# A change to a kernel

A Trainium2 kernel in raw Bass. Each change is traced through the code before it is run; then its result is given, and at the end why.

## The inputs

From the reference program:

~~~python
kernel_name = 'mk_seq_postln_d1_jaxref_r8_44db34'
~~~

The reference program's inputs, by name, type and shape:

~~~text
L0_attn_hidden_states: float32 [2, 1024, 512]
L0_attn_up_w: float32 [128, 512]
L0_attn_gate_w: float32 [128, 512]
L0_attn_local_point: float32 [128]
L0_attn_local_approx_output: float32 [512, 128]
L0_attn_fuse_weight: float32 [512, 128, 6]
L0_attn_discount_factor: float32 [6]
L0_attn_ffn_gate_w: float32 [1248, 512]
L0_attn_ffn_up_w: float32 [1248, 512]
L0_attn_ffn_down_w: float32 [512, 1248]
L0_ffn_c1_w: float32 [16, 512]
L0_ffn_c2_w: float32 [1792, 16]
L0_ffn_w1: float32 [1792, 512]
L0_ffn_w2t: float32 [1792, 512]
~~~

## The kernel

This version passes the check below. Parts that the changes do not touch are left out, as marked.

~~~python
from contextlib import ExitStack, contextmanager
import concourse.bass as bass
from concourse import mybir
F32 = mybir.dt.float32
F16 = mybir.dt.float16
BF16 = mybir.dt.bfloat16
I32 = mybir.dt.int32
U8 = mybir.dt.uint8
ALU = mybir.AluOpType
ACT = mybir.ActivationFunctionType
AX = mybir.AxisListType
ABSMAX = bass.bass_isa.ReduceOp.absmax
P = 128
TOKENS, H, S, G = 2048, 512, 128, 6
F1, F2, RANK, SPARSITY = 1248, 1792, 16, 32
THD, EPS = 2.5, 1e-5
KC = H // P
GT = 512
GROUPS = TOKENS // GT
TPG = GT // P
C1 = -(-F1 // P)
C2 = F2 // P
U1, U2 = C1 // 2, C2 // 2
BLOCKS = F2 // SPARSITY
COPIES = P // RANK
PICK_COLS = 448
PICKS = F2 // PICK_COLS
PB = PICK_COLS // SPARSITY
BPC = P // SPARSITY
W2_SLOT, W1_SLOT = 2 * H, 3 * H
W2_AT = 0
AUX_AT = W2_AT + C2 * W2_SLOT
AUX_WORDS = 2048
W1_AT = AUX_AT + AUX_WORDS
BIG_WORDS = W1_AT + C1 * W1_SLOT
TERMS = G + 1
RING = 3
XT_AT = W2_AT
FUSE_AT = XT_AT + 2 * KC * GT
UG_AT = FUSE_AT + (TERMS + 1) * H
TERM_AT = UG_AT + KC * 2 * S
assert TERM_AT + TERMS * GT <= W1_AT - W1_SLOT
TOP = 13
X1_SCALE = 2.0 ** 9
HID_SCALE = 2.0 ** -17
CONST_COLS = 4 + SPARSITY + P
MAX_ORDER = [("x", 0), ("t", 0), ("x", 1), ("c1", 0), ("t", 1), ("x", 2), ("t", 2), ("x", 3), ("t", 3), ("w", 0), ("w", 2)]
LOWER = 2.0 ** 34
class Steps:
    def __init__(self, engine, sem):
        self.engine, self.sem, self.base, self.n = engine, sem, 0, 0
    def did(self, instruction):
        instruction.then_inc(self.sem, 1)
        self.n += 1
    def settle(self):
        self.engine.wait_ge(self.sem, self.base + self.n)
    @contextmanager
    def loop(self, start, end, per):
        base, n = self.base, self.n
        with self.engine.Fori(start, end) as i:
            self.base, self.n = base + n + (i - start) * per, 0
            yield i
            assert self.n == per, (self.n, per)
        self.base, self.n = base, n + (end - start) * per
def program(nc, x, x_t, ug_t, point, discount, fuse_t, w1_all, c1_rep, c2_rep, w2_all, consts, out):
    ctx = ExitStack()
    with ctx:
        def sb(name, shape, dt):
            return ctx.enter_context(nc.sbuf_tensor(name, shape, dt))
        def sem(name):
            return ctx.enter_context(nc.semaphore(name))
        big = sb("big", [P, 2 * BIG_WORDS], F16)
        big16, big32 = big[:, :], big[:, :].bitcast(F32)
        rows = sb("rows", [P, GROUPS * TPG, H], F32)
        xs = sb("xs", [P, GROUPS * 2 * KC * GT], F16)
# ... lines 76 to 88 left out
        rev32 = const_sb[:, 4:4 + SPARSITY]
        ident32 = const_sb[:, 4 + SPARSITY:4 + SPARSITY + P]
        x_part, x_all = sc[:, 0:4], sc[:, 4:8]
        w_part, w_all = sc[:, 8:12], sc[:, 12:16]
# ... lines 93 to 96 left out
        spare, hid_out = sc[:, 48:52], sc[:, 52:53]
        factor = sc[:, 53:53 + G]
        c1_part, c1_all, c1_exp, c1_scale, c1_inv = [sc[:, i:i + 1] for i in range(59, 64)]
        stats = small[:, 0:24].rearrange("p (t s) -> p t s", t=TPG)
        mv = small[:, 24:32].rearrange("p (t s) -> p t s", t=TPG)
        ve, y, ya = small[:, 32:36], small[:, 36:40], small[:, 40:44]
        t_part, t_all = small[:, 0:4], small[:, 4:8]
        t_exp, t_scale, t_inv, t_in = small[:, 8:12], small[:, 12:16], small[:, 16:20], small[:, 20:24]
        f_part, f_max, f_exp, f_scale, f_inv = small[:, 24:27], small[:, 27:28], small[:, 28:29], small[:, 29:30], small[:, 30:31]
        fuse_scale = small[:, 31:31 + TERMS]
        u_max, d_max, d_two, k_two, factor_max = [small[:, i:i + 1] for i in range(38, 43)]
        def words(at, n):
            return big32[:, at:at + n]
        xt = [words(XT_AT + i * KC * GT, KC * GT) for i in range(2)]
        fuse_raw = [words(FUSE_AT + (m + 1) * H, H) for m in range(TERMS)]
        ug = words(UG_AT, KC * 2 * S)
        def fuse_part(m, part):
            at = 2 * (FUSE_AT + m * H) + part * H
            return big16[:, at:at + H]
        def term_part(m, part, a=0, n=GT):
            at = 2 * (TERM_AT + m * GT) + part * GT + a
            return big16[:, at:at + n]
        term = [work32[:, i * GT:(i + 1) * GT] for i in range(RING)]
        delta, keep, delta_keep = [work32[:, (RING + i) * GT:(RING + i + 1) * GT] for i in range(3)]
        w1_raw = words(W1_AT - W1_SLOT, C1 * W1_SLOT)
        w2_raw = words(W2_AT + W2_SLOT, C2 * W2_SLOT)
        def w1_part(s, k, part):
            at = 2 * W1_AT + k * 2 * H + part * H
            return lambda a, n: big16[:, bass.ds(s * (2 * W1_SLOT) + (at + a), n)]
        def w2_part(c, k, part):
            at = 2 * W2_AT + k * 2 * H + part * H
            return lambda a, n: big16[:, bass.ds(c * (2 * W2_SLOT) + (at + a), n)]
        def x_part16(g, part, kc, a=0, n=GT):
            return xs[:, bass.ds(g * (2 * KC * GT) + ((part * KC + kc) * GT + a), n)]
        act32 = [work32[:, j * GT:(j + 1) * GT] for j in range(2)]
        def act_part(pair, j, part, a=0, n=GT):
            return work[:, bass.ds((pair % 2) * (4 * GT) + (4 * GT + (2 * j + part) * GT + a), n)]
        def spare_x(g, a, n):
            return xs[:, g * 2 * KC * GT + a:g * 2 * KC * GT + a + n]
        c2_raw = spare_x(GROUPS - 2, 0, 2 * F2).bitcast(F32)
        c1_raw = spare_x(GROUPS - 1, 0, 2 * KC * P).bitcast(F32)
        c2_round = spare_x(GROUPS - 1, 2 * KC * P, F2).bitcast(BF16)
        a32 = AUX_AT
        x1_part = [big16[:, 2 * a32 + i * H:2 * a32 + (i + 1) * H] for i in range(2)]
        a16 = 2 * (a32 + H)
        z_rest = words(a32 + H, P)
        z_hi = big16[:, a16 + 256:a16 + 384].bitcast(BF16)
        z_mid = big16[:, a16 + 384:a16 + 512].bitcast(BF16)
        z_stack = big16[:, a16 + 512:a16 + 640].bitcast(BF16)
        hit = [big16[:, a16 + 640 + i * PICK_COLS:a16 + 640 + (i + 1) * PICK_COLS] for i in range(2)]
        rank = [big16[:, a16 + 1536 + i * PICK_COLS:a16 + 1536 + (i + 1) * PICK_COLS] for i in range(2)]
        block_max = [words(a32 + H + 1216 + i * 16, PB) for i in range(2)]
        lower16 = words(a32 + H + 1248, P // 2).bitcast(BF16)
        assert a32 + H + 1248 + P // 2 <= W1_AT
        mask_at = 2 * (W1_AT + 5 * W1_SLOT)
        mask = big16[:, mask_at:mask_at + TPG * 2 * P].bitcast(BF16)
        def bank(name):
            return ctx.enter_context(nc.psum_tensor(name, [P, 512], F32))
# ... lines 155 to 161 left out
        rows_in = [sem(f"rows_in{g}") for g in range(GROUPS)]
        w1_in = [sem("w1_in0"), sem("w1_in1")]
        w2_in = [sem("w2_in0"), sem("w2_in1")]
        out_done = sem("out_done")
        u_ready, delta_pre_ready, taylor_ready = sem("u_ready"), sem("delta_pre_ready"), sem("taylor_ready")
        term_used = sem("term_used")
        gate_ready, up_ready, down_ready = sem("gate_ready"), sem("up_ready"), sem("down_ready")
        x1t_ready, z_ready, score_ready = sem("x1t_ready"), sem("z_ready"), sem("score_ready")
        hid_ready, sparse_ready = sem("hid_ready"), sem("sparse_ready")
        factor_ready, fuse_hi, u_copied, xhi_ready = sem("factor_ready"), sem("fuse_hi"), sem("u_copied"), sem("xhi_ready")
        term_hi, c2_cast = sem("term_hi"), sem("c2_cast")
        silu_ready, act_hi = sem("silu_ready"), sem("act_hi")
        w1_hi, w2_hi = sem("w1_hi"), sem("w2_hi")
        x1_hi, x1t_copied, c1_hi = sem("x1_hi"), sem("x1t_copied"), sem("c1_hi")
        act_lo, max_ready, term_lo = sem("act_lo"), sem("max_ready"), sem("term_lo")
        vstep = sem("vstep")
        delta_ready, terms_ready, banks_added = sem("delta_ready"), sem("terms_ready"), sem("banks_added")
        u_measured, term_scaled, fuse_scaled, fuse_lo, c2_rest = [
            sem(n) for n in ("u_measured", "term_scaled", "fuse_scaled", "fuse_lo", "c2_rest")]
        max_part, x_scaled, w_scaled, xlo_ready = sem("max_part"), sem("x_scaled"), sem("w_scaled"), sem("xlo_ready")
        w1_lo, w2_lo, swiglu_ready = sem("w1_lo"), sem("w2_lo"), sem("swiglu_ready")
        x1_ready, x1_lo, z_stacked, score_used = sem("x1_ready"), sem("x1_lo"), sem("z_stacked"), sem("score_used")
        c1_scaled, c1_lo = sem("c1_scaled"), sem("c1_lo")
        f_scaled, t_scaled = sem("f_scaled"), sem("t_scaled")
        c2_stacked, mask_ready, rows_out = sem("c2_stacked"), sem("mask_ready"), sem("rows_out")
        W2_UNIT, W2_FIRST = 6, 2
        W1_PLAN = ((0, 2), (2, 4), (4, 6), (6, 10))
        N1 = GROUPS * C1
        def added(phase, g, t):
            return TPG * (1 + GROUPS * phase) + TPG * g + (t + 1)
        act_passed, vector_passed, tensor_passed = sem("act_passed"), sem("vector_passed"), sem("tensor_passed")
        FUSE_LOADS = ((0, 2), (2, 4), (4, TERMS))
        def u_bank(g):
            return (pa, pick_a)[g % 2]
        def delta_bank(g):
            return (pb, pick_b)[g % 2]
        def apart(engine, passed):
            engine.sem_inc(passed, 1)
        block = ctx.enter_context(nc.Block())
        @block.sync
        def _(sp):
            for kc in range(KC):
                sp.dma_start(ug[:, kc * 2 * S:(kc + 1) * 2 * S], ug_t[:, kc * 2 * S:(kc + 1) * 2 * S]).then_inc(first_in[kc], 16)
                sp.dma_start(xt[0][:, kc * GT:(kc + 1) * GT], x_t[:, kc, 0:GT]).then_inc(first_in[kc], 16)
            def load_xt(g):
                sp.dma_start(xt[g % 2].rearrange("p (k t) -> p k t", k=KC),
                             x_t[:, :, g * GT:(g + 1) * GT]).then_inc(xt_in[g % 2], 16)
            def load_rows(g):
                sp.dma_start(rows[:, g * TPG:(g + 1) * TPG, :],
                             x[g * GT:(g + 1) * GT, :].rearrange("(t p) m -> p t m", p=P)).then_inc(rows_in[g], 16)
            for dst, src in ((point_sb[:, :], point), (disc_sb[:, :], discount)):
                sp.dma_start(dst, src).then_inc(vectors_in, 16)
            for i, (m0, m1) in enumerate(FUSE_LOADS):
                sp.dma_start(words(FUSE_AT + (m0 + 1) * H, (m1 - m0) * H), fuse_t[:, m0 * H:m1 * H]).then_inc(fuse_in[i], 16)
            load_xt(1)
            for dst, src in ((const_sb[:, :], consts), (c1_raw, c1_rep)):
                sp.dma_start(dst, src).then_inc(small_in, 16)
            sp.dma_start(c2_raw, c2_rep).then_inc(c2_in, 16)
            load_rows(0)
            half = C1 // 2 * W1_SLOT
            def load_w1(i):
                sp.dma_start(w1_raw[:, i * half:(i + 1) * half], w1_all[:, i * half:(i + 1) * half]).then_inc(w1_in[i], 16)
# ... lines 224 to 232 left out
            sp.wait_ge(xlo_ready, GROUPS)
            half = C2 // 2 * W2_SLOT
            for i in range(2):
                if i:
                    sp.wait_ge(w1_lo, 3 * C1)
                sp.dma_start(w2_raw[:, i * half:(i + 1) * half], w2_all[:, i * half:(i + 1) * half]).then_inc(w2_in[i], 16)
            for g in range(GROUPS - 1):
                sp.wait_ge(rows_out, TPG * (g + 1))
# ... lines 241 to 248 left out
        def _(pe):
            def split_product(dst, weights, g, stop=True):
                apart(pe, tensor_passed)
                for kc in range(KC):
                    for wp, xp in ((0, 0), (0, 1), (1, 0)):
                        mm = nc.tensor.matmul(dst[:, :], weights(wp)(kc * P, P), x_part16(g, xp, kc),
                                              start=(kc == 0 and wp == xp), stop=(stop and kc == KC - 1 and wp == 1))
                return mm
            def second_product(pair, j, weights, first, last, done=None, free=None):
                for t in range(TPG):
                    if free is not None:
                        pe.wait_ge(banks_added, free(t))
                    if t == 0 or free is not None:
                        apart(pe, tensor_passed)
                    for ap, wp in ((0, 0), (0, 1), (1, 0)):
                        mm = nc.tensor.matmul(acc[t][:, :], act_part(pair, j, ap, t * P, P), weights(wp)(0, H),
                                              start=(first and ap == wp), stop=(last and ap == 1))
                    if done is not None:
                        mm.then_inc(done, 1)
# ... lines 268 to 301 left out
            def transposes(tile, dst, free):
                pe.wait_ge(x1_lo, tile + 1)
                pe.wait_ge(score_used, free)
                for part in range(2):
                    for kc in range(KC):
                        mm = nc.tensor.transpose(dst[:, :].bitcast(F16)[:, part * H + kc * P:part * H + (kc + 1) * P],
                                                 x1_part[part][:, kc * P:(kc + 1) * P], ident16[:, :])
                mm.then_inc(x1t_ready, 1)
            def z_product(tile, g, t, dst, free):
                pe.wait_ge(score_used, free)
                pe.wait_ge(x1t_copied, tile + 1)
                for kc in range(KC):
                    for wp, xp in ((0, 0), (0, 1), (1, 0)):
                        mm = nc.tensor.matmul(dst[:, 0:P], c1_parts[:, (wp * KC + kc) * P:(wp * KC + kc + 1) * P],
                                              x_part16(g, xp, kc, t * P, P),
                                              start=(kc == 0 and wp == xp), stop=(kc == KC - 1 and wp == 1))
                mm.then_inc(z_ready, 1)
            def scores(tile, k, dst):
                pe.wait_ge(z_stacked, tile + 1)
                nc.tensor.matmul(dst[:, 0:PICK_COLS], z_stack, c2_stack[:, k * PICK_COLS:(k + 1) * PICK_COLS],
                                 start=True, stop=True).then_inc(score_ready, 1)
            def unit1(g, u, tile=None, start=False):
                for j in range(2):
                    n = g * C1 + u * 2 + j
                    s = (C1 - 1 - j) - u * 2
                    if not (start and j == 0):
                        pe.wait_ge(silu_ready, n)
                    split_product(pa, lambda part: w1_part(s, 0, part), g).then_inc(gate_ready, 1)
                    if tile is not None:
                        if j == 1:
                            pe.wait_ge(score_used, tile * PICKS + (PICKS + 1))
                        scores(tile, 2 * j, pick_a)
                    if not (start and j == 0):
                        pe.wait_ge(swiglu_ready, n)
                    split_product(pb, lambda part: w1_part(s, 1, part), g).then_inc(up_ready, 1)
                    if tile is not None:
                        if j == 1:
                            pe.wait_ge(score_used, tile * PICKS + (PICKS + 2))
                        scores(tile, 2 * j + 1, pick_b)
            def down(g, u, kind, tile=None):
                before = g * U1 + u - 1
                for j in range(2):
                    m = before * 2 + j
                    slot = (C1 - 1 - j) - (u - 1) * 2 if kind != "last" else 1 - j
                    pe.wait_ge(act_lo, m + 1)
                    first, last = kind == "first" and j == 0, kind == "last" and j == 1
# ... lines 348 to 355 left out
            def group1(g):
                def t(u):
                    return (g - 1) * TPG + (u - 1)
                unit1(g, 1)
                down(g, 1, "first", t(1))
                with pe.Fori(2, U1) as u:
                    unit1(g, u, t(u - 1))
                    down(g, u, "middle", t(u))
# ... lines 364 to 366 left out
            for u in range(U1):
                pe.wait_ge(w1_lo, 3 * 2 * (u + 1))
                unit1(0, u, start=(u == 0))
                if u == 1:
# ... lines 371 to 383 left out
            def second2(g, u, kind, after_first):
                before = g * U2 + u - 1
                for j in range(2):
                    c = (u - 1) * 2 + j if kind != "last" else C2 - 2 + j
                    pe.wait_ge(act_lo, N1 + before * 2 + j + 1)
                    first, last = kind == "first" and j == 0, kind == "last" and j == 1
                    second_product(before + GROUPS * U1, j, lambda part: w2_part(c, 1, part), first, last,
                                   done=sparse_ready if last else None,
                                   free=(lambda t: added(2, g - 1, t)) if first else None)
                    if j == 0:
                        after_first()
            def hidden(dst, c, g, unit, j):
                apart(pe, tensor_passed)
                split_product(dst, lambda part: w2_part(c, 0, part), g, stop=False)
                if j == 0:
                    pe.wait_ge(mask_ready, unit + 1)
                for t in range(TPG):
                    mm = nc.tensor.matmul(dst[:, t * P:(t + 1) * P], mask[:, (t * 2 + j) * P:(t * 2 + j + 1) * P],
                                          lower16, start=False, stop=(t == TPG - 1))
                mm.then_inc(hid_ready, 1)
            def unit2(g, u, after_first, after_hidden, after_third, kind, start=False, by_tile=False):
                for j, dst in enumerate((pa, pb)):
                    n = g * C2 + u * 2 + j
                    if not start:
                        pe.wait_ge(act_hi, N1 + n - 1)
                    hidden(dst, u * 2 + j, g, g * U2 + u, j)
                    (after_first, after_hidden)[j]()
                if kind == "phase 1":
                    before = GROUPS * U1 - 1
                    for j in range(2):
                        pe.wait_ge(act_lo, before * 2 + j + 1)
                        second_product(before, j, lambda part: w1_part(1 - j, 2, part), False, j == 1,
                                       done=down_ready if j else None)
                        if j == 0:
                            after_third()
                    return
                second2(g, u, kind, after_third)
            pe.wait_ge(w2_lo, 2 * C2 + 2)
            pe.wait_ge(silu_ready, N1)
            pe.wait_ge(swiglu_ready, N1)
            def none():
                pass
            def s(tile, k):
                def go():
                    if k >= 2:
                        pe.wait_ge(score_used, tile * PICKS + (PICKS + k - 1))
                    scores(tile, k, pick_bank[k % 2])
                return go
            tile = (GROUPS - 1) * TPG - 1
            def first_two():
                s(tile, 0)()
                s(tile, 1)()
            unit2(0, 0, first_two, s(tile, 2), s(tile, 3), "phase 1", start=True)
            def z2(tile):
                return lambda: z_product(tile, GROUPS - 1, tile - (GROUPS - 1) * TPG, pick_b, tile * PICKS + 4)
            with pe.Fori(0, 2) as g:
                for i in range(2):
                    tile = g * 2 + ((GROUPS - 1) * TPG + i)
                    if i == 0:
                        unit2(g, 1, none, none, none, "first")
                        transposes(tile, pick_a, tile * PICKS + 3)
                    unit2(g, 3 * i + 2, z2(tile), none, s(tile, 0), "middle")
                    unit2(g, 3 * i + 3, s(tile, 1), none, s(tile, 2), "middle")
# ... lines 447 to 459 left out
            for t in range(TPG):
                for j in range(2):
                    for ap, wp in ((0, 0), (0, 1), (1, 0)):
                        mm = nc.tensor.matmul(acc[t][:, :], act_part(before + GROUPS * U1, j, ap, t * P, P),
                                              w2_part(C2 - 2 + j, 1, wp)(0, H), start=False, stop=(j == 1 and ap == 1))
                mm.then_inc(sparse_ready, 1)
        @block.scalar
        def _(act):
            act.wait_ge(vectors_in, 16 * 2)
            act.activation(factor, disc_sb[:, :], ACT.Exp, scale=-1.0).then_inc(factor_ready, 1)
            def fuse_high(m):
                if m:
                    act.wait_ge(fuse_lo, m)
                act.activation(fuse_part(m, 0), fuse_raw[m], ACT.Copy, scale=fuse_scale[:, m:m + 1]).then_inc(fuse_hi, 1)
            def x_hi(g, i):
                act.wait_ge(x_scaled, g + 1)
                act.activation(xs[:, bass.ds(g * (2 * KC * GT), KC * GT)], xt[i], ACT.Copy,
                               scale=x_scale[:, bass.ds(g, 1)]).then_inc(xhi_ready, 1)
            def terms_high(g):
                act.wait_ge(u_ready, g + 1)
# ... lines 480 to 483 left out
                for m in range(TERMS):
# ... lines 485 to 496 left out
                    if g == 1 and m == 1:
                        x_hi(1, 1)
            def w1_high(d0, d1):
                for d in range(d0, d1):
                    s = C1 - 1 - d
                    for k in range(3):
                        if d:
                            act.wait_ge(w1_lo, 3 * (d - 1) + k + 1)
                        act.activation(w1_part(s, k, 0)(0, H), w1_raw[:, s * W1_SLOT + k * H:s * W1_SLOT + (k + 1) * H],
                                       ACT.Copy, scale=w_scale[:, 0:1]).then_inc(w1_hi, 1)
            act.wait_ge(fuse_scaled, 1)
            terms_high(0)
            x_hi(0, 0)
            terms_high(1)
            act.wait_ge(c1_scaled, 1)
            act.activation(c1_parts[:, 0:KC * P], c1_raw, ACT.Copy, scale=c1_scale).then_inc(c1_hi, 1)
            act.wait_ge(c2_in, 16)
            act.activation(c2_round, c2_raw, ACT.Copy).then_inc(c2_cast, 1)
            act.wait_ge(c2_rest, 1)
            act.activation(c2_round, c2_raw, ACT.Copy).then_inc(c2_cast, 1)
            terms_high(2)
            act.wait_ge(c2_stacked, 1)
            x_hi(2, 0)
            terms_high(3)
            x_hi(3, 1)
            act.wait_ge(w_scaled, 1)
            w1_high(*W1_PLAN[0])
            def swiglu(g, u, start=False, tile=None, weights=None):
                pair = g * U1 + u
                for j in range(2):
                    n = g * C1 + u * 2 + j
                    act.wait_ge(gate_ready, n + 1)
                    if not start:
                        act.wait_ge(act_lo, n - 1)
                    apart(act, act_passed)
                    act.activation(act32[j], pa[:, :], ACT.Silu, scale=gate_out[:, bass.ds(g, 1)]).then_inc(silu_ready, 1)
                    if weights is not None and j == 1:
                        w2_high(weights + 1, weights + 2)
                    act.wait_ge(swiglu_ready, n + 1)
                    apart(act, act_passed)
                    act.activation(act_part(pair, j, 0), act32[j], ACT.Copy).then_inc(act_hi, 1)
                    if weights is not None and j == 0:
                        w2_high(weights, weights + 1)
                    if tile is not None:
                        if j == 0:
                            x1_high(tile)
                        else:
                            x1t_copy(g - 1, u - 1, pick_a)
                if weights is not None:
                    w2_high(weights + W2_FIRST, W2_UNIT if weights == 0 else C2)
            def x1_high(tile):
                act.wait_ge(x1_ready, tile + 1)
                apart(act, act_passed)
                act.activation(x1_part[0], rows[:, bass.ds(tile, 1), :].rearrange("p a m -> p (a m)"), ACT.Copy,
                               scale=X1_SCALE).then_inc(x1_hi, 1)
            def x1t_copy(g, t, src):
                act.wait_ge(x1t_ready, g * TPG + (t + 1))
                apart(act, act_passed)
                dst = xs[:, bass.ds(g * (2 * KC * GT), 2 * KC * GT)].rearrange("p (k t) -> p k t", k=2 * KC)
                act.activation(dst[:, :, bass.ds(t * P, P)], src[:, :].bitcast(F16).rearrange("p (k t) -> p k t", k=2 * KC),
                               ACT.Copy).then_inc(x1t_copied, 1)
            def w2_high(c0, c1):
                act.wait_ge(w_scaled, 2)
                with act.Fori(c0, c1) as c:
                    for k in range(2):
                        act.wait_ge(w2_lo, c * 2 + (k + 1))
                        apart(act, act_passed)
                        act.activation(w2_part(c, k, 0)(0, H), big32[:, bass.ds(c * W2_SLOT + (W2_AT + W2_SLOT + k * H), H)],
                                       ACT.Copy, scale=w_scale[:, 1:2]).then_inc(w2_hi, 1)
            for u in range(U1):
                if u < 2:
                    w1_high(*W1_PLAN[1 + 2 * u])
                swiglu(0, u, start=(u == 0), weights=0 if u == U1 - 1 else None)
                if u == 0:
                    w1_high(*W1_PLAN[2])
            swiglu(1, 0, weights=W2_UNIT)
            act.wait_ge(w2_lo, 2 * C2 + 2)
            with act.Fori(1, GROUPS - 1) as g:
                with act.Fori(1, U1) as u:
                    swiglu(g, u, tile=g * TPG + u - (TPG + 1))
                swiglu(g + 1, 0)
            with act.Fori(1, U1) as u:
                swiglu(GROUPS - 1, u, tile=u + (GROUPS - 1) * TPG - (TPG + 1))
            def hidden(g, u, t=None):
                for j in range(2):
                    n = g * C2 + u * 2 + j
                    act.wait_ge(hid_ready, n + 1)
                    act.wait_ge(act_lo, N1 + n - 1)
                    apart(act, act_passed)
                    act.activation(act32[j], (pa, pb)[j][:, :], ACT.Relu, scale=HID_SCALE)
                    act.activation(act_part(GROUPS * U1 + g * U2 + u, j, 0), (pa, pb)[j][:, :], ACT.Relu,
                                   scale=HID_SCALE).then_inc(act_hi, 1)
                if t is not None:
                    x1_high(t + (GROUPS - 1) * TPG)
                    x1t_copy(GROUPS - 1, t, pick_a)
            with act.Fori(0, 2) as g:
                hidden(g, 0)
                for i in range(2):
                    hidden(g, 3 * i + 1, g * 2 + i)
                    hidden(g, 3 * i + 2)
                    hidden(g, 3 * i + 3)
            with act.Fori(2, GROUPS) as g:
# ... lines 599 to 602 left out
            def reduce_max(i):
                what, col = MAX_ORDER[i]
                part, whole = {"x": (x_part, x_all), "t": (t_part, t_all), "w": (w_part, w_all), "c1": (c1_part, c1_all)}[what]
                pool.wait_ge(max_part, i + 1)
                nc.gpsimd.partition_all_reduce(whole[:, col:col + 1], part[:, col:col + 1], P, ABSMAX).then_inc(max_ready, 1)
            def low(pair, j, n):
                pool.wait_ge(act_hi, n + 1)
                nc.gpsimd.tensor_tensor(act_part(pair, j, 1), act32[j], act_part(pair, j, 0), ALU.subtract).then_inc(act_lo, 1)
            def terms_low(g):
                for m in range(TERMS):
                    n = g * TERMS + m
                    pool.wait_ge(term_hi, n + 1)
                    nc.gpsimd.tensor_tensor(term_part(m, 1), term[n % RING], term_part(m, 0), ALU.subtract).then_inc(term_lo, 1)
            for i in range(len(MAX_ORDER) - 1):
                reduce_max(i)
                if MAX_ORDER[i][0] == "t":
                    terms_low(MAX_ORDER[i][1])
            with pool.Fori(0, 3) as u:
                for j in range(2):
                    low(u, j, u * 2 + j)
            reduce_max(len(MAX_ORDER) - 1)
            with pool.Fori(3, GROUPS * (U1 + U2)) as u:
                for j in range(2):
                    low(u, j, u * 2 + j)
        @block.vector
        def _(dve):
            v = nc.vector
            steps = Steps(dve, vstep)
            step, settle = steps.did, steps.settle
            dve.sem_inc(banks_added, TPG)
            dve.sem_inc(score_used, PICKS)
            dve.sem_inc(w2_lo, 2)
            def power_scales(m, e, s, inv, signal):
                m, e, s, inv = (a.bitcast(I32) for a in (m, e, s, inv))
                step(v.tensor_scalar(e, m, 0x7F800000, None, ALU.bitwise_and))
                settle()
                step(v.tensor_scalar(e, e, float((127 - 40) << 23), float((127 + 40) << 23), ALU.max, ALU.min))
                settle()
                step(v.tensor_scalar(inv, e, float(-(TOP << 23)), None, ALU.add))
                v.tensor_scalar(s, e, -1.0, float((254 + TOP) << 23), ALU.mult, ALU.add).then_inc(signal, 1)
            def take_tile(tile, t, scalar):
                r = rows[:, bass.ds(tile, 1), :].rearrange("p a m -> p (a m)")
                v.scalar_tensor_tensor(out=r, in0=acc[t][:, :], scalar=scalar, in1=r,
                                       op0=ALU.mult, op1=ALU.add).then_inc(banks_added, 1)
            def small_constants():
                dve.wait_ge(small_in, 16 * 2)
                step(v.tensor_copy(ident16[:, :], ident32))
                step(v.tensor_copy(rev16[:, :], rev32))
            def rest_c2():
                dve.wait_ge(c2_cast, 1)
                v.scalar_tensor_tensor(out=c2_raw, in0=c2_round, scalar=c2_later, in1=c2_raw,
                                       op0=ALU.mult, op1=ALU.add).then_inc(c2_rest, 1)
            def stack_c2():
                dve.wait_ge(c2_cast, 2)
                v.scalar_tensor_tensor(out=c2_stack[:, :], in0=c2_round, scalar=c2_last, in1=c2_raw,
                                       op0=ALU.mult, op1=ALU.add).then_inc(c2_stacked, 1)
            def w1_max(i):
                dve.wait_ge(w1_in[i // 3], 16)
                at = (i // 3 * 5 + i % 3 * 2) * W1_SLOT
                n = (1 if i % 3 == 2 else 2) * W1_SLOT
                step(v.tensor_reduce(w1_part_max[:, i:i + 1], w1_raw[:, at:at + n], axis=AX.X, op=ALU.max,
                                     apply_absolute_value=True))
            def w1_low(d0, d1):
                for d in range(d0, d1):
                    s = C1 - 1 - d
                    for k in range(3):
                        dve.wait_ge(w1_hi, 3 * d + k + 1)
                        v.scalar_tensor_tensor(out=w1_part(s, k, 1)(0, H), in0=w1_raw[:, s * W1_SLOT + k * H:s * W1_SLOT + (k + 1) * H],
                                               scalar=w_scale[:, 0:1], in1=w1_part(s, k, 0)(0, H),
                                               op0=ALU.mult, op1=ALU.subtract).then_inc(w1_lo, 1)
            def scale_phase1():
                dve.wait_ge(max_ready, MAX_ORDER.index(("w", 0)) + 1)
                power_scales(w_all[:, 0:1], w_exp[:, 0:1], w_scale[:, 0:1], w_inv[:, 0:1], w_scaled)
            def scale_phase1_sums():
                dve.wait_ge(w_scaled, 1)
                dve.wait_ge(x_scaled, GROUPS)
                settle()
                step(v.tensor_scalar(gate_out, x_inv, w_inv[:, 0:1], None, ALU.mult))
                step(v.tensor_scalar(up_out, x_scale, w_scale[:, 0:1], 2.0 ** -59, ALU.mult, ALU.mult))
                settle()
                step(v.scalar_tensor_tensor(out=spare, in0=gate_out, scalar=2.0 ** 59, in1=gate_out, op0=ALU.mult, op1=ALU.mult))
                settle()
                step(v.tensor_scalar(down_out, spare, w_inv[:, 0:1], None, ALU.mult))
                settle()
            def fuse_max(i):
                m0, m1 = FUSE_LOADS[i]
                dve.wait_ge(fuse_in[i], 16)
                step(v.tensor_reduce(f_part[:, i:i + 1], words(FUSE_AT + (m0 + 1) * H, (m1 - m0) * H), axis=AX.X, op=ALU.max,
                                     apply_absolute_value=True))
            def scale_fuse():
# ... lines 693 to 703 left out
            def x_max(g):
                if g == 0:
                    for kc in range(KC):
                        dve.wait_ge(first_in[kc], 32)
                else:
                    dve.wait_ge(xt_in[g % 2], 16 * ((g + 1) // 2))
                v.tensor_reduce(x_part[:, g:g + 1], xt[g % 2], axis=AX.X, op=ALU.max,
                                apply_absolute_value=True).then_inc(max_part, 1)
            def measure(g):
                dve.wait_ge(u_ready, g + 1)
                step(v.tensor_reduce(u_max, u_bank(g)[:, :], axis=AX.X, op=ALU.max, apply_absolute_value=True))
                dve.wait_ge(vectors_in, 16 * 2)
                dve.wait_ge(delta_pre_ready, g + 1)
                v.tensor_scalar(delta, delta_bank(g)[:, :], point_sb[:, 0:1], None, ALU.subtract).then_inc(delta_ready, 1)
                dve.wait_ge(delta_ready, g + 1)
                step(v.tensor_reduce(d_max, delta, axis=AX.X, op=ALU.max, apply_absolute_value=True))
# ... lines 720 to 732 left out
            def scale_terms(g):
                dve.wait_ge(max_ready, MAX_ORDER.index(("t", g)) + 1)
                power_scales(t_all[:, g:g + 1], t_exp[:, g:g + 1], t_scale[:, g:g + 1], t_inv[:, g:g + 1], t_scaled)
                dve.wait_ge(t_scaled, g + 1)
                v.tensor_tensor(t_in[:, g:g + 1], t_scale[:, g:g + 1], f_inv, ALU.mult).then_inc(term_scaled, 1)
            def keep_delta():
                step(v.scalar_tensor_tensor(out=keep, in0=delta, scalar=-THD, in1=delta, op0=ALU.is_ge, op1=ALU.mult))
                settle()
                step(v.scalar_tensor_tensor(out=delta_keep, in0=delta, scalar=THD, in1=keep, op0=ALU.is_le, op1=ALU.mult))
# ... lines 742 to 760 left out
            def between_terms(g, m):
                if g == 1:
                    if m == 1:
                        take_taylor(0)
                    elif m == 2:
                        x_low(1)
                    elif m == 3:
                        scale_c1()
# ... lines 769 to 784 left out
            def fuse_low(m):
                dve.wait_ge(fuse_hi, m + 1)
                v.scalar_tensor_tensor(out=fuse_part(m, 1), in0=fuse_raw[m], scalar=fuse_scale[:, m:m + 1], in1=fuse_part(m, 0),
                                       op0=ALU.mult, op1=ALU.subtract).then_inc(fuse_lo, 1)
            def x_low(g):
                dve.wait_ge(xhi_ready, g + 1)
                lo = xs[:, ((g * 2 + 1) * KC) * GT:((g * 2 + 2) * KC) * GT]
                hi = xs[:, (g * 2 * KC) * GT:((g * 2 + 1) * KC) * GT]
                v.scalar_tensor_tensor(out=lo, in0=xt[g % 2], scalar=x_scale[:, g:g + 1], in1=hi,
                                       op0=ALU.mult, op1=ALU.subtract).then_inc(xlo_ready, 1)
            def scale_c1():
                dve.wait_ge(max_ready, MAX_ORDER.index(("c1", 0)) + 1)
                power_scales(c1_all, c1_exp, c1_scale, c1_inv, c1_scaled)
            def low_c1():
                dve.wait_ge(c1_hi, 1)
                v.scalar_tensor_tensor(out=c1_parts[:, KC * P:2 * KC * P], in0=c1_raw, scalar=c1_scale,
                                       in1=c1_parts[:, 0:KC * P], op0=ALU.mult, op1=ALU.subtract).then_inc(c1_lo, 1)
            def take_taylor(g):
                dve.wait_ge(rows_in[g], 16)
                for t in range(TPG):
                    dve.wait_ge(taylor_ready, g * TPG + t + 1)
                    take_tile(g * TPG + t, t, t_inv[:, g:g + 1])
            for g in range(GROUPS):
                if g == 1:
                    x_low(0)
                x_max(g)
                if g == 0:
# ... lines 812 to 828 left out
            scale_phase1_sums()
            w1_low(*W1_PLAN[0])
            take_taylor(GROUPS - 1)
            def swiglu(g, u, j):
                n = g * C1 + u * 2 + j
                dve.wait_ge(up_ready, n + 1)
                dve.wait_ge(silu_ready, n + 1)
                v.scalar_tensor_tensor(out=act32[j], in0=pb[:, :], scalar=up_out[:, bass.ds(g, 1)], in1=act32[j],
                                       op0=ALU.mult, op1=ALU.mult).then_inc(swiglu_ready, 1)
            def row(g, t):
                return rows[:, bass.ds(g * TPG + t, 1), :].rearrange("p a m -> p (a m)")
            def take(g, ready, scalar, tiles=range(TPG)):
                for t in tiles:
                    dve.wait_ge(ready, g * TPG + (t + 1))
                    take_tile(g * TPG + t, t, scalar)
            def moments(g, phase, tiles=range(TPG)):
                for t in tiles:
                    dve.wait_ge(banks_added, added(phase, g, t))
                    apart(dve, vector_passed)
                    step(v.bn_stats(stats[:, t, :], row(g, t)))
                settle()
                apart(dve, vector_passed)
                for t in tiles:
                    step(v.bn_aggr(mv[:, t, :], stats[:, t, :]))
# ... lines 853 to 872 left out
            NEWTON = 3
            NORM_STEPS = 2 * TPG + 3 + 3 * NEWTON
            def x1_low(tile):
                dve.wait_ge(x1_hi, tile + 1)
                v.scalar_tensor_tensor(out=x1_part[1], in0=rows[:, bass.ds(tile, 1), :].rearrange("p a m -> p (a m)"),
                                       scalar=X1_SCALE, in1=x1_part[0], op0=ALU.mult, op1=ALU.subtract).then_inc(x1_lo, 1)
            def stack_z(tile, src):
                dve.wait_ge(z_ready, tile + 1)
                z = src[:, 0:P]
                step(v.tensor_copy(z_hi, z))
                settle()
                step(v.scalar_tensor_tensor(out=z_rest, in0=z_hi, scalar=z_later, in1=z, op0=ALU.mult, op1=ALU.add))
                settle()
                step(v.tensor_copy(z_mid, z_rest))
                settle()
                v.scalar_tensor_tensor(out=z_stack, in0=z_mid, scalar=z_last, in1=z_rest,
                                       op0=ALU.mult, op1=ALU.add).then_inc(z_stacked, 1)
            Z_STEPS, PICK_STEPS = 3, 3
            def pick(tile, k, src):
                q = tile * PICKS + k
                b = k % 2
                s = src[:, 0:PICK_COLS].rearrange("p (b j) -> p b j", j=SPARSITY)
                h = hit[b].rearrange("p (b j) -> p b j", j=SPARSITY)
                r = rank[b].rearrange("p (b j) -> p b j", j=SPARSITY)
                dve.wait_ge(score_ready, q + 1)
                step(v.tensor_reduce(block_max[b], s, axis=AX.X, op=ALU.max))
                settle()
                v.tensor_tensor(h, s, block_max[b].unsqueeze(2).broadcast_to([P, PB, SPARSITY]), ALU.is_equal).then_inc(score_used, 1)
                dve.wait_ge(score_used, PICKS + q + 1)
                step(v.tensor_tensor(r, h, rev16[:, :].unsqueeze(1).broadcast_to([P, PB, SPARSITY]), ALU.mult))
                settle()
                step(v.tensor_reduce(winner[:, bass.ds(tile, 1), k * PB:(k + 1) * PB].rearrange("p a b -> p (a b)"), r,
                                     axis=AX.X, op=ALU.max))
            def w2_low(c0, c1):
                dve.wait_ge(w_scaled, 2)
                with dve.Fori(c0, c1) as c:
                    for k in range(2):
                        dve.wait_ge(w2_hi, c * 2 + (k + 1))
                        v.scalar_tensor_tensor(out=w2_part(c, k, 1)(0, H), in0=big32[:, bass.ds(c * W2_SLOT + (W2_AT + W2_SLOT + k * H), H)],
                                               scalar=w_scale[:, 1:2], in1=w2_part(c, k, 0)(0, H),
                                               op0=ALU.mult, op1=ALU.subtract).then_inc(w2_lo, 1)
            def w2_max(i):
                dve.wait_ge(w2_in[i // 2], 16)
                quarter = C2 * W2_SLOT // 4
                step(v.tensor_reduce(x_part[:, i:i + 1], w2_raw[:, i * quarter:(i + 1) * quarter], axis=AX.X,
                                     op=ALU.max, apply_absolute_value=True))
            def scale_phase2():
                settle()
                v.tensor_reduce(w_part[:, 2:3], x_part, axis=AX.X, op=ALU.max).then_inc(max_part, 1)
                dve.wait_ge(max_ready, len(MAX_ORDER))
                power_scales(w_all[:, 2:3], w_exp[:, 1:2], w_scale[:, 1:2], w_inv[:, 1:2], w_scaled)
                settle()
                dve.wait_ge(w_scaled, 2)
                step(v.scalar_tensor_tensor(out=hid_out, in0=w_inv[:, 1:2], scalar=2.0 ** 8, in1=w_inv[:, 1:2],
                                            op0=ALU.mult, op1=ALU.mult))
            for u in range(U1):
                if u < 2:
                    w1_low(*W1_PLAN[1 + 2 * u])
                swiglu(0, u, 0)
                if u in (2, 3):
                    w2_max(2 * u - 4)
                if u == U1 - 1:
                    w2_low(0, W2_FIRST)
                swiglu(0, u, 1)
                if u == 0:
                    w1_low(*W1_PLAN[2])
                    x_low(2)
                    x_low(3)
                if u in (2, 3):
                    w2_max(2 * u - 3)
                if u == 3:
                    dve.wait_ge(w1_lo, 3 * C1)
                    step(v.tensor_scalar(lower16, ident32, -LOWER, None, ALU.mult))
                    scale_phase2()
                if u == U1 - 1:
                    w2_low(W2_FIRST, W2_UNIT)
            swiglu(1, 0, 0)
            w2_low(W2_UNIT, W2_UNIT + W2_FIRST)
            swiglu(1, 0, 1)
            w2_low(W2_UNIT + W2_FIRST, C2)
            def unit1(g, u, tile, nxt=None):
                stack_z(tile, pick_b)
                pick(tile, 0, pick_a)
                swiglu(g, u, 0)
                pick(tile, 1, pick_b)
                if nxt is not None:
                    x1_low(nxt)
                pick(tile, 2, pick_a)
                swiglu(g, u, 1)
                pick(tile, 3, pick_b)
            TILE_STEPS = Z_STEPS + PICKS * PICK_STEPS
            def group1(g):
                moments(g - 1, 1)
                swiglu(g, 1, 0)
                normalise(g - 1, x1_ready)
                swiglu(g, 1, 1)
                x1_low(g * TPG - TPG)
                with steps.loop(2, U1, TILE_STEPS) as u:
                    unit1(g, u, (g - 1) * TPG + (u - 2), (g - 1) * TPG + (u - 1))
            dve.wait_ge(w2_lo, 2 * C2 + 2)
            take(0, down_ready, down_out[:, 0:1])
            with steps.loop(1, GROUPS - 1, NORM_STEPS + TPG * TILE_STEPS) as g:
                group1(g)
                unit1(g + 1, 0, g * TPG - 1)
                take(g, down_ready, down_out[:, bass.ds(g, 1)])
            group1(GROUPS - 1)
            def make_mask(g, u):
                if not (isinstance(g, int) and isinstance(u, int) and g == u == 0):
                    dve.wait_ge(hid_ready, (g * U2 + u) * 2)
                shape = [P, TPG, 2 * BPC, SPARSITY]
                v.tensor_tensor(mask.rearrange("p (t b j) -> p t b j", t=TPG, b=2 * BPC),
                                rev16[:, :].unsqueeze(1).unsqueeze(1).broadcast_to(shape),
                                winner[:, bass.ds(g * TPG, TPG), bass.ds(u * (2 * BPC), 2 * BPC)].unsqueeze(3).broadcast_to(shape),
                                ALU.not_equal).then_inc(mask_ready, 1)
            tile = (GROUPS - 1) * TPG - 1
            settle()
            dve.wait_ge(up_ready, N1)
            make_mask(0, 0)
            stack_z(tile, pick_b)
            for k in range(PICKS):
                pick(tile, k, pick_bank[k % 2])
            take(GROUPS - 1, down_ready, down_out[:, GROUPS - 1:GROUPS])
            def picked_units(g, norm):
                for i in range(2):
                    tile = g * 2 + ((GROUPS - 1) * TPG + i)
# ... lines 998 to 1012 left out
            def norm_phase1():
                moments(GROUPS - 1, 1)
                normalise(GROUPS - 1, x1_ready)
            def norm_phase2(g):
                moments(g, 2)
                normalise(g, rows_out)
# ... lines 1019 to 1033 left out
INPUTS = ["x", "x_t", "ug_t", "point", "discount", "fuse_t", "w1_all", "c1_rep", "c2_rep", "w2_all", "consts"]
def constants():
    import numpy as np
    c = np.zeros((P, CONST_COLS), np.float32)
    for p in range(P):
        piece = p // RANK
        for at, cut in ((0, piece // 3), (2, piece % 3)):
            c[p, at] = -1.0 if cut >= 1 else 0.0
            c[p, at + 1] = -1.0 if cut == 2 else 0.0
    c[:, 4:4 + SPARSITY] = np.arange(SPARSITY, 0, -1)
    c[:, 4 + SPARSITY:] = np.eye(P)
    return c
def kernel(L0_attn_hidden_states, L0_attn_up_w, L0_attn_gate_w, L0_attn_local_point, L0_attn_local_approx_output,
# ... lines 1047 to 1053 left out
    X = a(L0_attn_hidden_states).reshape(TOKENS, H)
    def chunks_first(w):
        return w.reshape(-1, P, KC, P).transpose(3, 0, 2, 1)
    def padded(w, axis):
        pad = [(0, 0), (0, 0)]
        pad[axis] = (0, C1 * P - F1)
        return np.pad(w, pad)
    gate, up = (chunks_first(padded(a(w), 0)).reshape(P, C1, H) for w in (L0_attn_ffn_gate_w, L0_attn_ffn_up_w))
    down = padded(a(L0_attn_ffn_down_w), 1).T.reshape(C1, P, H).transpose(1, 0, 2)
    w1 = chunks_first(a(L0_ffn_w1)).reshape(P, C2, H)
    w2 = a(L0_ffn_w2t).reshape(C2, P, H).transpose(1, 0, 2)
    fuse = np.concatenate([a(L0_attn_local_approx_output)[:, :, None], a(L0_attn_fuse_weight)], axis=2)
    ug = np.concatenate([a(L0_attn_up_w), a(L0_attn_gate_w)], axis=0)
    arrays = {
# ... lines 1068 to 1071 left out
        "discount": np.tile(a(L0_attn_discount_factor).reshape(1, G), (P, 1)),
        "fuse_t": fuse.transpose(1, 2, 0).reshape(S, -1),
        "w1_all": np.stack([gate, up, down], axis=2).reshape(P, -1),
        "c1_rep": np.tile(a(L0_ffn_c1_w).T.reshape(KC, P, RANK).transpose(1, 0, 2), (1, 1, COPIES)).reshape(P, -1),
        "c2_rep": np.tile(a(L0_ffn_c2_w).T, (COPIES, 1)),
# ... lines 1077 to 1081 left out
    args = [nc.dram_tensor(f"in_{k}", arrays[k].shape, F32, kind="ExternalInput").ap() for k in INPUTS]
    args.append(nc.dram_tensor("out_0", (TOKENS, H), F32, kind="ExternalOutput").ap())
# ... lines 1084 to 1087 left out
~~~

## The check

Each version is built for the chip and then run in the instruction-level simulator with its race detector on. The run must end, and the outputs must be finite and agree with the reference within bounds. A version can fail by a data race, a semaphore race, a deadlock, NaN or inf, wrong values, a read of memory that it has not written, or a refusal by the build. The simulator fills memory that was never written with NaN and refuses most reads of bytes that still belong to an earlier tile. The race detector takes semaphore waits and drains, with what follows from them, as order. Queue order serves between TensorE's matmuls and transposes, except in the row-tile case below; on another engine it does not order a compute instruction's write after an earlier compute instruction's read, whatever the distance. It also counts as data races, when nothing orders them, two engines on one PSUM bank and 32-partition quadrant, reads included; two matmuls from different row tiles of one tiling mode into one bank and quadrant; and two Pool instructions in which different Q7 cores both read or both write the same 16 partitions, the cores being counted from each operand's start partition. A wait on an engine's compute instruction covers its earlier compute instructions. Most reads of SBUF or PSUM bytes last written under another tensor's name are refused, padding included.

## Change 1, to the kernel above

~~~diff
--- before.py
+++ after.py
@@ -28,6 +28,7 @@
 PB = PICK_COLS // SPARSITY
 BPC = P // SPARSITY
 W2_SLOT, W1_SLOT = 2 * H, 3 * H
+W2_SHIFT = 2 * W2_SLOT
 W2_AT = 0
 AUX_AT = W2_AT + C2 * W2_SLOT
 AUX_WORDS = 2048
@@ -119,7 +120,7 @@
         term = [work32[:, i * GT:(i + 1) * GT] for i in range(RING)]
         delta, keep, delta_keep = [work32[:, (RING + i) * GT:(RING + i + 1) * GT] for i in range(3)]
         w1_raw = words(W1_AT - W1_SLOT, C1 * W1_SLOT)
-        w2_raw = words(W2_AT + W2_SLOT, C2 * W2_SLOT)
+        w2_raw = words(W2_AT + W2_SHIFT, C2 * W2_SLOT)
         def w1_part(s, k, part):
             at = 2 * W1_AT + k * 2 * H + part * H
             return lambda a, n: big16[:, bass.ds(s * (2 * W1_SLOT) + (at + a), n)]
@@ -184,8 +185,8 @@
         c1_scaled, c1_lo = sem("c1_scaled"), sem("c1_lo")
         f_scaled, t_scaled = sem("f_scaled"), sem("t_scaled")
         c2_stacked, mask_ready, rows_out = sem("c2_stacked"), sem("mask_ready"), sem("rows_out")
-        W2_UNIT, W2_FIRST = 6, 2
-        W1_PLAN = ((0, 2), (2, 4), (4, 6), (6, 10))
+        W2_UNIT, W2_FIRST = 6, 3
+        W1_PLAN = ((0, 2), (2, 4), (4, 6), (6, 8), (8, 10))
         N1 = GROUPS * C1
         def added(phase, g, t):
             return TPG * (1 + GROUPS * phase) + TPG * g + (t + 1)
@@ -418,7 +419,7 @@
                             after_third()
                     return
                 second2(g, u, kind, after_third)
-            pe.wait_ge(w2_lo, 2 * C2 + 2)
+            pe.wait_ge(w2_lo, 2 * C2 + 4)
             pe.wait_ge(silu_ready, N1)
             pe.wait_ge(swiglu_ready, N1)
             def none():
@@ -531,12 +532,12 @@
                     apart(act, act_passed)
                     act.activation(act32[j], pa[:, :], ACT.Silu, scale=gate_out[:, bass.ds(g, 1)]).then_inc(silu_ready, 1)
                     if weights is not None and j == 1:
-                        w2_high(weights + 1, weights + 2)
+                        w2_high(weights + W2_FIRST - 1, weights + W2_FIRST)
                     act.wait_ge(swiglu_ready, n + 1)
                     apart(act, act_passed)
                     act.activation(act_part(pair, j, 0), act32[j], ACT.Copy).then_inc(act_hi, 1)
                     if weights is not None and j == 0:
-                        w2_high(weights, weights + 1)
+                        w2_high(weights, weights + W2_FIRST - 1)
                     if tile is not None:
                         if j == 0:
                             x1_high(tile)
@@ -561,16 +562,16 @@
                     for k in range(2):
                         act.wait_ge(w2_lo, c * 2 + (k + 1))
                         apart(act, act_passed)
-                        act.activation(w2_part(c, k, 0)(0, H), big32[:, bass.ds(c * W2_SLOT + (W2_AT + W2_SLOT + k * H), H)],
+                        act.activation(w2_part(c, k, 0)(0, H), big32[:, bass.ds(c * W2_SLOT + (W2_AT + W2_SHIFT + k * H), H)],
                                        ACT.Copy, scale=w_scale[:, 1:2]).then_inc(w2_hi, 1)
             for u in range(U1):
-                if u < 2:
-                    w1_high(*W1_PLAN[1 + 2 * u])
+                if u == 0:
+                    w1_high(*W1_PLAN[1])
                 swiglu(0, u, start=(u == 0), weights=0 if u == U1 - 1 else None)
-                if u == 0:
-                    w1_high(*W1_PLAN[2])
+                if u < 3:
+                    w1_high(*W1_PLAN[2 + u])
             swiglu(1, 0, weights=W2_UNIT)
-            act.wait_ge(w2_lo, 2 * C2 + 2)
+            act.wait_ge(w2_lo, 2 * C2 + 4)
             with act.Fori(1, GROUPS - 1) as g:
                 with act.Fori(1, U1) as u:
                     swiglu(g, u, tile=g * TPG + u - (TPG + 1))
@@ -631,7 +632,7 @@
             step, settle = steps.did, steps.settle
             dve.sem_inc(banks_added, TPG)
             dve.sem_inc(score_used, PICKS)
-            dve.sem_inc(w2_lo, 2)
+            dve.sem_inc(w2_lo, 4)
             def power_scales(m, e, s, inv, signal):
                 m, e, s, inv = (a.bitcast(I32) for a in (m, e, s, inv))
                 step(v.tensor_scalar(e, m, 0x7F800000, None, ALU.bitwise_and))
@@ -908,7 +909,7 @@
                 with dve.Fori(c0, c1) as c:
                     for k in range(2):
                         dve.wait_ge(w2_hi, c * 2 + (k + 1))
-                        v.scalar_tensor_tensor(out=w2_part(c, k, 1)(0, H), in0=big32[:, bass.ds(c * W2_SLOT + (W2_AT + W2_SLOT + k * H), H)],
+                        v.scalar_tensor_tensor(out=w2_part(c, k, 1)(0, H), in0=big32[:, bass.ds(c * W2_SLOT + (W2_AT + W2_SHIFT + k * H), H)],
                                                scalar=w_scale[:, 1:2], in1=w2_part(c, k, 0)(0, H),
                                                op0=ALU.mult, op1=ALU.subtract).then_inc(w2_lo, 1)
             def w2_max(i):
@@ -926,23 +927,24 @@
                 step(v.scalar_tensor_tensor(out=hid_out, in0=w_inv[:, 1:2], scalar=2.0 ** 8, in1=w_inv[:, 1:2],
                                             op0=ALU.mult, op1=ALU.mult))
             for u in range(U1):
-                if u < 2:
-                    w1_low(*W1_PLAN[1 + 2 * u])
+                if u == 0:
+                    w1_low(*W1_PLAN[1])
                 swiglu(0, u, 0)
-                if u in (2, 3):
-                    w2_max(2 * u - 4)
+                if u == 1:
+                    x_low(2)
+                    x_low(3)
+                if u == 3:
+                    w2_max(1)
                 if u == U1 - 1:
                     w2_low(0, W2_FIRST)
                 swiglu(0, u, 1)
-                if u == 0:
-                    w1_low(*W1_PLAN[2])
-                    x_low(2)
-                    x_low(3)
-                if u in (2, 3):
-                    w2_max(2 * u - 3)
+                if u < 3:
+                    w1_low(*W1_PLAN[2 + u])
+                if u == 2:
+                    w2_max(0)
                 if u == 3:
-                    dve.wait_ge(w1_lo, 3 * C1)
-                    step(v.tensor_scalar(lower16, ident32, -LOWER, None, ALU.mult))
+                    w2_max(2)
+                    w2_max(3)
                     scale_phase2()
                 if u == U1 - 1:
                     w2_low(W2_FIRST, W2_UNIT)
@@ -950,6 +952,8 @@
             w2_low(W2_UNIT, W2_UNIT + W2_FIRST)
             swiglu(1, 0, 1)
             w2_low(W2_UNIT + W2_FIRST, C2)
+            settle()
+            step(v.tensor_scalar(lower16, ident32, -LOWER, None, ALU.mult))
             def unit1(g, u, tile, nxt=None):
                 stack_z(tile, pick_b)
                 pick(tile, 0, pick_a)
@@ -969,7 +973,7 @@
                 x1_low(g * TPG - TPG)
                 with steps.loop(2, U1, TILE_STEPS) as u:
                     unit1(g, u, (g - 1) * TPG + (u - 2), (g - 1) * TPG + (u - 1))
-            dve.wait_ge(w2_lo, 2 * C2 + 2)
+            dve.wait_ge(w2_lo, 2 * C2 + 4)
             take(0, down_ready, down_out[:, 0:1])
             with steps.loop(1, GROUPS - 1, NORM_STEPS + TPG * TILE_STEPS) as g:
                 group1(g)
~~~

### Trace

**Step 1. The hunks, in order.**
1. `W2_SHIFT = 2 * W2_SLOT` is a new constant, 2048 words.
2. `w2_raw` starts at `W2_AT + W2_SHIFT` instead of one slot in.
3. `W2_FIRST` goes from 2 to 3, and `W1_PLAN` gets five entries.
4. PE waits on `w2_lo` for `2 * C2 + 4`.
5. ACT `swiglu`: the `w2_high` split follows `W2_FIRST`.
6. ACT `w2_high`: the raw address is shifted. The w1 schedule is spread over u = 0..2, and the final wait is changed.
7. DVE: `dve.sem_inc(w2_lo, 4)`.
8. DVE `w2_low`: the raw address is shifted.
9. DVE main loop: `x_low(2)`, `x_low(3)`, the `w1_low` calls and the `w2_max` calls move. The wait `w1_lo >= 3*C1` and the `lower16` write are removed from u == 3.
10. `settle()` plus the `lower16` write are added after the last `w2_low`.
11. DVE waits on `w2_lo` for `2 * C2 + 4` before the `take`.

**Step 2. Layout in words.** C1 = 10, C2 = 14, U1 = 5, U2 = 7. `AUX_AT` = 14336, `W1_AT` = 16384. `w1_raw` is 14848..30208. The w2 parts are 0..14336. `w2_raw` was 1024..15360 and is now 2048..16384, ending exactly at `W1_AT`, so no w1 part is overwritten. The tensor `big` keeps its size.

**Step 3. Do the DMA loads overwrite live data?** Load 0 covers 2048..9216. It newly covers 8192..9216, which is `ug`. It waits `xlo_ready >= 4`, so `x_low(3)` has finished. DVE runs that after `measure(3)`, which waited `u_ready` and `delta_pre_ready` at 4. The producers of those signals are partly left out (up_and_delta), but their names tie them to the last `ug` products. Load 1 covers 9216..16384, and its new part 15360..16384 holds w1 raw slot 0. `sp.wait_ge(w1_lo, 3 * C1)` covers the DVE reads, and each low waited for its `w1_hi`, so the ACT reads are covered too. Both loads hold on the printed lines.

**Step 4. Is the two-slot hi/lo chain right?** `w2_part(c,k,0)` and `w2_part(c,k,1)` occupy words c*1024 + k*512 and the following 512. That is raw (c-2, k).
- c = 0, k = 0: ACT waits `w2_lo >= 1`, met by the initial 4. It writes 0..256, free of raw data.
- c = 2, k = 0: it waits for 5, meaning low(0,0) is done, the exact reader of 2048..2560.
- c = 13, k = 1: it waits for 28 = 4 + 24, meaning low(11,1) is done.

DVE writes part 1 after `w2_hi >= c*2+k+1`, whose ACT instruction waited for the same low. The final total is 4 + 28 = 32 = `2*C2+4`. All three waits agree.

**Step 5. Can the new w1 schedule deadlock?** DVE and ACT both run plan entry 1 (2..4) before u = 0, then entries 2, 3 and 4 after u = 0, 1 and 2. PE needs `w1_lo` 6, 12, 18, 24, 30 at u = 0..4.
- At u = 1, 12 is reached by entry 1.
- At u = 2, 18 comes after u = 0.
- At u = 3, 24 comes after u = 1.
- At u = 4, 30 comes after u = 2.

Each count is produced at least one unit early, so no cycle appears.

**Step 6. Do the maxima and scales order correctly?** `w2_max(0)` runs at the end of u = 2, `w2_max(1)` in the middle of u = 3, and 2 and 3 at its end. Load 0 depends on `x_low(3)` at u = 1, which is earlier. Load 1 depends on `w1_lo` = 30, reached at the end of u = 2. `scale_phase2` waits for Pool's last reduction, which follows three units of `low` and needs `act_hi` 6, reached in u = 2. All four columns of `x_part` are written before the `settle()` there. No cycle and no missing column.

**Step 7. Interleaving with W2_FIRST = 3.** In unit 4, ACT issues hi for 0..1 after j = 0, hi for 2 after the j = 1 Silu, then hi for 3..5 after the j = 1 copy. DVE issues swiglu j = 0, low 0..2, swiglu j = 1, low 3..5. Low(2) needs hi(2), which sits before ACT's wait for `swiglu_ready` of j = 1. In group 1, unit 0, the ranges are 6..7, 8, 9..13 against 6..8, 9..13. They match.

**Step 8. Is the moved `lower16` write ordered?** `lower16` is `words(a32 + H + 1248, 64)`: 14336 + 512 + 1248 = 16096, so 16096..16160. Raw w2 slot 13 is now 2048 + 13*1024 = 15360..16384, and its k = 1 row is 15872..16384, which contains `lower16`. The last trip of `w2_low(W2_UNIT + W2_FIRST, C2)`, c = 13 and k = 1, reads
`in0=big32[:, bass.ds(c * W2_SLOT + (W2_AT + W2_SHIFT + k * H), H)]`.
The ACT reader of those bytes is covered by `dve.wait_ge(w2_hi, 28)`. The DVE read itself must finish before
`step(v.tensor_scalar(lower16, ident32, -LOWER, None, ALU.mult))`.

**Step 9. What does `settle()` wait for?** It waits on `vstep` for `base + n`. Only `step(...)` raises `vstep`. `w2_low` ends in `.then_inc(w2_lo, 1)` and `swiglu` in `.then_inc(swiglu_ready, 1)`, and neither counts. The last `step` before this point is `hid_out` in `scale_phase2`, at u = 3. The target was therefore reachable long before low(13,1), and `settle()` passes while that read may be in flight. The wait that would cover it, `dve.wait_ge(w2_lo, 2 * C2 + 4)`, stands after the `lower16` write in program order. The loop exit supplies no completion wait. Under the check, queue order on VectorE does not order a write after an earlier read. The Trainium skill's VectorE page says the per-op DRAIN is a start gap and not a data-visibility fence, so it is no substitute for a wait. The removed version had `dve.wait_ge(w1_lo, 3 * C1)` for the same kind of reader. This read/write pair is unordered on every schedule.

**Step 10. Remaining uses.** PE reads `lower16` after `mask_ready`, and DVE raises that after later `settle()` calls covering the new step, so the consumer is ordered. The other AUX buffers are written after the `w2_lo` waits for 32 on DVE and ACT. The step lies outside `steps.loop`, so no assert changes.

**Step 11. Weighing.** The slot chain, loads and schedule hold as far as printed. The one fault is the DVE write of 16096..16160 against the DVE read of 15872..16384 just before it, with a `settle()` on the wrong semaphore between them. Values would probably come out right, so the forecast is a data race report.

Verdict before the run: it fails with a data race (chance of passing: 5 in 100).

### Result

The version failed with a data race.

~~~text
RaceCondition: Single-core race (core 0)
WRITE(big) without proper synchronization with prior op READ(big) which is DVE instruction #256, but this WRITE is only synchronized with DVE instructions through #252.
Prior Instruction I-7389 : DVE TensorScalarPtr out=[dt.float16@big_set:R[DVE_tmp_7387][[63488, 128], [1, 512]]] in=[dt.float32@big_set:R[DVE_tmp_7394][[31744, 128], [1, 512]], dt.float32@sc_set+33:[[64, 128], [1, 1]], dt.float16@big_set:R[DVE_tmp_7400][[63488, 128], [1, 512]]] op0=AluOpType.mult reverse0=False op1=AluOpType.subtract reverse1=False apply_transpose=False is_tensor_scalar_addr=False is_scalar_tensor_tensor=True is_tensor_tensor_scan=False negate_second_output=False  update:S[w2_lo]++1
Current Instruction I-7405 : DVE TensorScalarPtr wait:S[vstep]>=100 out=[dt.bfloat16@big_set+32192:[[63488, 128], [1, 128]]] in=[dt.float32@const_sb_set+36:[[164, 128], [1, 128]], -17179869184] op0=AluOpType.mult reverse0=False op1=AluOpType.bypass reverse1=False apply_transpose=False is_tensor_scalar_addr=False is_scalar_tensor_tensor=False is_tensor_tensor_scan=False negate_second_output=False  update:S[vstep]++1
~~~

## Why change 1 failed

Another version passed the same check. Against the failing version:

~~~diff
--- before.py
+++ after.py
@@ -952,7 +952,7 @@
             w2_low(W2_UNIT, W2_UNIT + W2_FIRST)
             swiglu(1, 0, 1)
             w2_low(W2_UNIT + W2_FIRST, C2)
-            settle()
+            dve.wait_ge(w2_lo, 2 * C2 + 4)
             step(v.tensor_scalar(lower16, ident32, -LOWER, None, ALU.mult))
             def unit1(g, u, tile, nxt=None):
                 stack_z(tile, pick_b)
~~~

The reported pair is the last trip of `w2_low(W2_UNIT + W2_FIRST, C2)` and the moved `lower16` write. With `W2_SHIFT` = 2048, raw slot 13, k = 1 is words 15872..16384. `lower16` is 16096..16160, and 16096 words is the printed offset 32192.

The write waits only on `settle()`, the printed `vstep>=100`. `w2_low` raises `w2_lo`, not `vstep`, so low(13,1), #256, is uncovered. The cover through #252 fits the handshake: `dve.wait_ge(w2_hi, 28)` follows an ACT instruction that waited `w2_lo` >= 28 = 4 + 24, that is low(11,1), four lows earlier.

Before the change raw w2 ended at 15360. `lower16` then overlapped only raw w1 slot 0, which `dve.wait_ge(w1_lo, 3 * C1)` protected.

The repair waits for 4 + 28 = 32, which includes low(13,1), and so makes a real completion order. The deciding rule, that queue order on another engine does not order a write after an earlier read, comes from the stated check and the message. The Trainium skill's VectorE page measures stale same-engine reads after writes, not a write overtaking an earlier read, so harm on a chip is unclear (not run).

The trace in hindsight. The forecast was right. Step 9 decided it, on the addresses of step 8: `settle()` counts `vstep`, while the last reader raises `w2_lo`. The message settles the pair and the useless wait. The pass of the repaired version settles, for the check only, the doubts about the two-slot chain, the spread w1 schedule and the loads. Step 3 rested on the left-out producers of `u_ready` and `delta_pre_ready` for the overwrite of `ug`. Step 11's "Values would probably come out right" is a guess, not run.

To carry over. When a staging area is shifted and a constant write is moved behind its last reader, recompute the overlap and check that the wait before the write covers this reader, for example by counting the semaphore that this reader, or a later compute instruction of its engine, raises. Here `settle()` waits for the last instruction issued through `step`, so it covers that one and earlier ones, and nothing issued after it.
